# A change to a kernel

A Trainium2 kernel in Tile for eight cores. Each change is traced through the code before it is run; then its result is given, and at the end why.

## The inputs

From the reference program:

~~~python
kernel_name = 'mk_flamingo_gated_d1_seqx_r2_1efce2'
~~~

The reference program's inputs, by name, type and shape, before any split over the cores:

~~~text
x: bfloat16 [16, 100, 512]
ctx_1024: bfloat16 [16, 722, 512]
g_xattn: bfloat16 [1]
g_ffn: bfloat16 [1]
L0_xattn_w_sim: bfloat16 [1536]
L0_xattn_b_sim: bfloat16 [1]
L0_xattn_W_qv: bfloat16 [2048, 512]
L0_xattn_b_qv: bfloat16 [512]
L0_ffn_q_w: bfloat16 [512, 512]
L0_ffn_q_b: bfloat16 [512]
L0_ffn_k_w: bfloat16 [512, 256]
L0_ffn_k_b: bfloat16 [256]
L0_ffn_v_w: bfloat16 [512, 256]
L0_ffn_v_b: bfloat16 [256]
L0_ffn_o_w: bfloat16 [512, 512]
L0_ffn_o_b: bfloat16 [512]
L0_ffn_router_w: bfloat16 [512, 8]
L0_ffn_router_b: bfloat16 [8]
L0_ffn_w1: bfloat16 [8, 512, 1024]
L0_ffn_b1: bfloat16 [8, 1024]
L0_ffn_w2: bfloat16 [8, 1024, 512]
L0_ffn_b2: bfloat16 [8, 512]
~~~

## The kernel

This version passes the check below.

~~~python
import concourse.bass as bass
import concourse.tile as tile
from concourse import mybir
from concourse.kernels.custom_comms.operand import get_peer_info
from concourse.libnrt import ArmIdentity
BF = mybir.dt.bfloat16
F32 = mybir.dt.float32
AF = mybir.ActivationFunctionType
ALU = mybir.AluOpType
AX = mybir.AxisListType
ET_ = mybir.EngineType
CORES = ("core_a", "core_b", "hbm")
T = 100
L = 722
NE = 8
SOLO = 2
def input_shard_spec():
    return {"x": (CORES, None, None), "ctx_1024": (CORES, None, None)}
def kernel(tc, ins, outs):
    nc = tc.nc
    out = outs[0]
    V, S, G, P = nc.vector, nc.scalar, nc.gpsimd, nc.tensor
    D = nc.sync.dma_start
    with tc.sbuf_pool(name="sb", bufs=1) as sb, tc.psum_pool(name="ps", bufs=1) as psp:
        def t(name, shape, dt=BF):
            return sb.tile(shape, dt, name=name)
        def bank(name, shape, dt=F32):
            return psp.tile(shape, dt, name=name, tag="w", bufs=8)
        def pair(name, shape, dt=BF):
            return [t(f"{name}{b}", shape, dt) for b in range(2)]
        def row2(ap):
            return ap.rearrange("(o c) -> o c", o=1)
        ones = t("ones", [128, 512])
        V.memset(ones[:], 1.0)
        ident = t("ident", [128, 128])
        identf = t("identf", [128, 128], F32)
        mhalf = t("mhalf", [128, 1], F32)
        lastrow = t("lastrow", [T + 1, T])
        xid = t("xid", [T + 1, T])
        QBO, KBO, VBO, RBO, LW = 0, 512, 1024, 1280, 1288
        line = t("line", [128, LW])
        vaug = pair("vaug", [T, 16, 17])
        lom = t("lom", [128, 1], F32)
        pidx = t("pidx", [128, 1], mybir.dt.int32)
        E, En = pair("E", [T, L]), pair("En", [T, 768])
        x_sb = [t(f"x{b}", [T + 1, 512]) for b in range(2)]
        wline, spread = t("wline", [128, 1024]), t("spread", [128, T])
        rows = t("rows", [4, 128])
        grow = t("grow", [1, 4])
        ctx_sb = [t(f"ctx{b}", [128, 6, 512]) for b in range(2)]
        wqv = sb.tile([128, 16, 512], BF, name="wqv", tag="big")
        def load_ctx(b):
            main = ins["ctx_1024"][b, 0:640, :].rearrange("(p t) d -> p t d", t=5)
            for lo, hi in ((0, 2), (2, 4), (4, 5)):
                D(out=ctx_sb[b][:, lo:hi, :], in_=main[:, lo:hi, :])
            D(out=ctx_sb[b][0:82, 5, :], in_=ins["ctx_1024"][b, 640:722, :])
        def load_w(i):
            D(out=wqv[:, 4 * i:4 * i + 4, :], in_=ins["L0_xattn_W_qv"][512 * i:512 * i + 512, :].rearrange("(k p) n -> p k n", p=128))
        D(out=x_sb[0][0:T, :], in_=ins["x"][0])
        S.dma_start(out=wline[96:128, :], in_=row2(ins["L0_xattn_w_sim"][512:1536]).to_broadcast([32, 1024]))
        G.memset(wline[0:96, :], 0.0)
        V.memset(spread[:], 0.0)
        V.memset(spread[96:128, :], 0.03125)
        S.dma_start(out=grow[:, 0:1], in_=row2(ins["g_xattn"]))
        S.dma_start(out=grow[:, 1:2], in_=row2(ins["g_ffn"]))
        load_ctx(0)
        D(out=x_sb[1][0:T, :], in_=ins["x"][1])
        load_w(0)
        load_ctx(1)
        load_w(1)
        kwc = t("kwc", [128, 4, 256])
        D(out=kwc[:], in_=ins["L0_ffn_k_w"].rearrange("(k p) n -> p k n", p=128))
        qw = t("qw", [128, 4, 512])
        D(out=qw[:], in_=ins["L0_ffn_q_w"].rearrange("(k p) n -> p k n", p=128))
        load_w(2)
        load_w(3)
        vw = t("vw", [128, 4, 256])
        ow = t("ow", [128, 2, 512])
        rw = t("rw", [128, 4, 8])
        rows2 = t("rows2", [68, 128])
        b2_sb = t("b2_sb", [8, 512])
        def load_small():
            for u in range(2):
                D(out=line[0:1, QBO:QBO + 512].rearrange("o (h u c) -> o h u c", u=2, c=16)[:, :, u, :],
                  in_=ins["L0_ffn_q_b"].rearrange("(o h c) -> o h c", o=1, c=32)[:, :, 0:16])
                D(out=line[0:1, KBO:KBO + 512].rearrange("o (h u c) -> o h u c", u=2, c=16)[:, :, u, :],
                  in_=ins["L0_ffn_k_b"].rearrange("(o h c) -> o h c", o=1, c=16))
            D(out=vw[:], in_=ins["L0_ffn_v_w"].rearrange("(k p) n -> p k n", p=128))
            D(out=line[0:1, VBO:VBO + 256], in_=row2(ins["L0_ffn_v_b"]))
            D(out=ow[:], in_=ins["L0_ffn_o_w"][0:256, :].rearrange("(k p) n -> p k n", p=128))
            D(out=rw[:], in_=ins["L0_ffn_router_w"].rearrange("(k p) n -> p k n", p=128))
            D(out=line[0:1, RBO:RBO + 8], in_=row2(ins["L0_ffn_router_b"]))
            D(out=rows2[0:4, :], in_=ins["L0_ffn_o_b"].rearrange("(r c) -> r c", c=128))
            D(out=rows2[4:68, :], in_=ins["L0_ffn_b1"].rearrange("e (r c) -> (e r) c", c=128))
            D(out=b2_sb[:], in_=ins["L0_ffn_b2"][:, :])
        def load_expert(e, nm):
            w1 = sb.tile([128, 4, 1024], BF, name=f"w1_{nm}", tag="w1", bufs=5)
            D(out=w1[:], in_=ins["L0_ffn_w1"][e].rearrange("(k p) n -> p k n", p=128))
            w2 = sb.tile([128, 8, 512], BF, name=f"w2_{nm}", tag="w2", bufs=5)
            D(out=w2[:], in_=ins["L0_ffn_w2"][e].rearrange("(k p) n -> p k n", p=128))
            return w1, w2
        OB, B1 = 0, 4
        colsb = t("colsb", [128, 4])
        cols2 = t("cols2", [128, 68], F32)
        tg = t("tg", [128, 4], F32)
        def junk(n):
            for _ in range(n):
                pj = bank("junk", [128, 512])
                P.matmul(pj[:], lhsT=ones[:, 0:128], rhs=ones[:, 0:512], start=True, stop=True)
        def ln_stats(src, nm):
            st = t(f"st_{nm}", [T, 6], F32)
            mv = t(f"mv_{nm}", [T, 2], F32)
            V.bn_stats(out=st[:], in_=src)
            V.bn_aggr(out=mv[:], in_=st[:])
            rs = t(f"rs_{nm}", [T, 1], F32)
            V.tensor_scalar(out=rs[:], in0=mv[:, 1:2], scalar1=1e-5, scalar2=None, op0=ALU.add)
            G.tensor_tensor(out=rs[:], in0=rs[:], in1=mhalf[0:T, :], op=ALU.pow)
            return mv, rs
        encT, encST, encG, hqT, ehqT, ehcT, hsT = (pair(n, [128, 4, T]) for n in ("encT", "encST", "encG", "hqT", "ehqT", "ehcT", "hsT"))
        enc = pair("enc", [T, 512])
        encS = [sb.tile([T, 512], BF, name=f"encS{b}", tag=f"rowA{b}") for b in range(2)]
        eu = [sb.tile([T, 512], BF, name=f"eu{b}", tag=f"rowB{b}") for b in range(2)]
        ctxT = pair("ctxT", [128, 4, L])
        nm, m, rinv, r = (pair(n, [T, 1], F32) for n in ("nm", "m", "rinv", "r"))
        nmh, rsum = pair("nmh", [T, 2], F32), pair("rsum", [T, 2], F32)
        ET = pair("ET", [128, 6, T])
        sims = [[None] * 2 for _ in range(2)]
        ys, x2s, bases, hss, lnx, pw, phs, phcs, pcs = ([None] * 2 for _ in range(9))
        rb = pair("rb", [T, 128], F32)
        ecol = pair("ecol", [T, 1])
        def w_bcast():
            for i in range(2):
                pw[i] = bank(f"pw{i}", [T, 512])
                P.matmul(pw[i][:], lhsT=spread[:], rhs=wline[:, (1 - i) * 512:(2 - i) * 512], start=True, stop=True)
        def stats_x(b):
            lnx[b] = ln_stats(x_sb[b][0:T, :], f"x{b}")
        def do_eu(b):
            V.scalar_tensor_tensor(out=eu[b][:], in0=x_sb[b][0:T, :], scalar=lnx[b][0][:, 0:1], in1=pw[0][:], op0=ALU.subtract, op1=ALU.mult)
        def do_encS(b):
            V.scalar_tensor_tensor(out=encS[b][:], in0=eu[b][:], scalar=lnx[b][1][:], in1=pw[1][:], op0=ALU.mult, op1=ALU.add)
        def do_enc(b):
            mv, rs = lnx[b]
            V.tensor_scalar(out=enc[b][:], in0=x_sb[b][0:T, :], scalar1=mv[:, 0:1], scalar2=rs[:], op0=ALU.subtract, op1=ALU.mult)
        def row_tr(src, dst, nm_):
            pt = bank(nm_, [128, 4, T], BF)
            for k in range(4):
                P.transpose(pt[:, k, :], src[:, k * 128:(k + 1) * 128], ident[0:T, 0:T])
            S.copy(out=dst[:], in_=pt[:])
            return pt
        def enc_gate(b):
            V.tensor_scalar(out=encG[b][:], in0=encT[b][:], scalar1=tg[:, 0:1], scalar2=None, op0=ALU.mult)
        def ctx_tr(b, q):
            pc = bank(f"ctxp{b}_{q}", [128, 4, 256], BF)
            for tt in (2 * q, 2 * q + 1):
                n = 128 if tt < 5 else 82
                o = (tt % 2) * 128
                for k in range(4):
                    P.transpose(pc[:, k, o:o + n], ctx_sb[b][0:n, tt, k * 128:(k + 1) * 128], ident[0:n, 0:n])
            return pc
        def ctx_ev(b, q, pc, op, k0, k1):
            wdt = 256 if q < 2 else 210
            op(out=ctxT[b][:, k0:k1, q * 256:q * 256 + wdt], in_=pc[:, k0:k1, 0:wdt])
        def sim_mm(b, h):
            sims[b][h] = bank(f"sim{b}{h}", [T, 361])
            for k in range(4):
                P.matmul(sims[b][h][:], lhsT=encST[b][:, k, :], rhs=ctxT[b][:, k, h * 361:(h + 1) * 361], start=k == 0, stop=k == 3)
            V.tensor_reduce(out=nmh[b][:, h:h + 1], in_=sims[b][h][:], axis=AX.X, op=ALU.max, negate=True)
        def soft(b):
            V.tensor_tensor(out=nm[b][:], in0=nmh[b][:, 0:1], in1=nmh[b][:, 1:2], op=ALU.min)
            for u in range(2):
                S.activation(out=E[b][:, u * 361:(u + 1) * 361], in_=sims[b][u][:], func=AF.Exp, bias=nm[b][:], accum_out=rsum[b][:, u:u + 1])
        def soft2(b):
            V.tensor_tensor(out=rinv[b][:], in0=rsum[b][:, 0:1], in1=rsum[b][:, 1:2], op=ALU.add)
            V.reciprocal(out=rinv[b][:], in_=rinv[b][:])
            V.tensor_scalar(out=En[b][:, 0:L], in0=E[b][:], scalar1=rinv[b][:], scalar2=None, op0=ALU.mult)
        def et_mm(b):
            pe = bank(f"ETp{b}", [128, 6, T], BF)
            for tt in range(6):
                P.transpose(pe[:, tt, :], En[b][:, tt * 128:tt * 128 + 128], ident[0:T, 0:T])
            V.tensor_copy(out=ET[b][:, 0:3, :], in_=pe[:, 0:3, :])
            S.copy(out=ET[b][:, 3:6, :], in_=pe[:, 3:6, :])
        def hq_mm(b):
            ph = bank(f"hqp{b}", [128, 4, T])
            for k in range(4):
                for tt in range(6):
                    n = 128 if tt < 5 else 82
                    P.matmul(ph[:, k, :], lhsT=ctx_sb[b][0:n, tt, k * 128:(k + 1) * 128], rhs=ET[b][0:n, tt, :], start=tt == 0, stop=tt == 5)
            S.activation(out=hqT[b][:], in_=ph[:], func=AF.Copy, scale=tg[:, 0:1])
            V.tensor_tensor(out=ehqT[b][:], in0=ph[:], in1=encG[b][:], op=ALU.mult)
        def r_mm(b):
            pr = bank(f"rt{b}", [T, 1])
            for k in range(4):
                P.matmul(pr[:], lhsT=encT[b][:, k, :], rhs=colsb[:, k:k + 1], start=k == 0, stop=k == 3)
            V.tensor_scalar(out=m[b][:], in0=nm[b][:], scalar1=-1.0, scalar2=tg[0:T, 2:3], op0=ALU.mult, op1=ALU.add)
            V.tensor_tensor(out=r[b][:], in0=pr[:], in1=m[b][:], op=ALU.add)
            G.tensor_copy(out=rb[b][:], in_=r[b][:].to_broadcast([T, 128]))
        def prow_mm(b):
            prow = bank(f"rrow{b}", [128, T])
            P.matmul(prow[:], lhsT=rb[b][:], rhs=identf[0:T, 0:T], start=True, stop=True)
            nR = t(f"nR{b}", [128, 1], F32)
            V.tensor_reduce(out=nR[:], in_=prow[:], axis=AX.X, op=ALU.max, negate=True)
            S.activation(out=ecol[b][:], in_=r[b][:], func=AF.Exp, bias=nR[0:T, :])
        def hc_mm(b):
            phc = bank(f"hcp{b}", [128, 5])
            for k in range(4):
                P.matmul(phc[:, k:k + 1], lhsT=enc[b][:, k * 128:(k + 1) * 128], rhs=ecol[b][:], start=True, stop=True)
            P.matmul(phc[:, 4:5], lhsT=ones[0:T, 0:128], rhs=ecol[b][:], start=True, stop=True)
            rS = t(f"rS{b}", [128, 1], F32)
            V.reciprocal(out=rS[:], in_=phc[:, 4:5])
            hc = t(f"hc{b}", [128, 4], F32)
            V.tensor_scalar(out=hc[:], in0=phc[:, 0:4], scalar1=rS[:], scalar2=None, op0=ALU.mult)
            G.tensor_tensor(out=ehcT[b][:], in0=encG[b][:], in1=hc[:].unsqueeze(2).to_broadcast([128, 4, T]), op=ALU.mult)
        def y_part(b, part, kidx, stop=False, ks=range(4)):
            for k in ks:
                P.matmul(ys[b][:], lhsT=part[b][:, k, :], rhs=wqv[:, kidx + k, :], start=False, stop=stop and k == 3)
        def y_begin(b):
            ys[b] = bank(f"y{b}", [T, 512])
            P.matmul(ys[b][:], lhsT=xid[:], rhs=x_sb[b][:], start=True, stop=False)
            y_part(b, encG, 0)
        def x2_ln(b):
            mv, rs = ln_stats(ys[b][:], f"y{b}")
            hs = sb.tile([T, 512], BF, name=f"hs{b}", tag=f"rowB{b}")
            for u in range(2):
                c = slice(u * 256, u * 256 + 256)
                V.tensor_scalar(out=hs[:, c], in0=ys[b][:, c], scalar1=mv[:, 0:1], scalar2=rs[:], op0=ALU.subtract, op1=ALU.mult)
            x2s[b], hss[b] = (mv, rs), hs
        def base_coef(b):
            mv, rs = x2s[b]
            ab = t(f"ab{b}", [T, 2], F32)
            G.tensor_tensor(out=ab[:, 1:2], in0=rs[:], in1=tg[0:T, 1:2], op=ALU.mult)
            G.tensor_scalar(out=ab[:, 0:1], in0=ab[:, 1:2], scalar1=1.0, scalar2=None, op0=ALU.add)
            G.tensor_tensor(out=ab[:, 1:2], in0=ab[:, 1:2], in1=mv[:, 0:1], op=ALU.mult)
            G.tensor_scalar(out=ab[:, 1:2], in0=ab[:, 1:2], scalar1=-1.0, scalar2=None, op0=ALU.mult)
            x2s[b] = ab
        def base_op(b):
            ab = x2s[b]
            base = t(f"base{b}", [T, 512], F32)
            S.activation(out=base[:], in_=ys[b][:], func=AF.Identity, scale=ab[:, 0:1], bias=ab[:, 1:2])
            bases[b] = base
        qd = qw[:].rearrange("p k (h u c) -> p k h u c", u=2, c=16)
        kd = t("kd", [128, 4, 16, 2, 16])
        QT, KT, mT = pair("QT", [128, 4, T]), pair("KT", [128, 4, T]), t("mT", [128, 4, 2, T])
        aoT = pair("aoT", [128, 2, T])
        nm16 = pair("nm16_", [T, 4, 4])
        psts, EA, aon = ([[None] * 4 for _ in range(2)] for _ in range(3))
        def dup():
            for u in range(2):
                if u:
                    G.tensor_copy(out=qd[:, :, :, 1, :], in_=qd[:, :, :, 0, :])
                G.tensor_copy(out=kd[:, :, :, u, :], in_=kwc[:].rearrange("p k (h c) -> p k h c", c=16))
        def hs_tr(b):
            pt = bank(f"hsp{b}", [128, 4, T], BF)
            for k in range(4):
                P.transpose(pt[:, k, :], hss[b][:, k * 128:(k + 1) * 128], ident[0:T, 0:T])
            S.copy(out=hsT[b][:], in_=pt[:])
        def q_mm(b):
            pq = bank(f"pq{b}", [128, 4, T])
            for tt in range(4):
                P.matmul(pq[:, tt], lhsT=line[:, QBO + tt * 128:QBO + (tt + 1) * 128], rhs=ones[:, 0:T], start=True, stop=False)
                for k in range(4):
                    P.matmul(pq[:, tt], lhsT=qd[:, k, 4 * tt:4 * tt + 4].rearrange("p h u c -> p (h u c)"), rhs=hsT[b][:, k, :], start=False, stop=k == 3)
            qhi = t(f"qhi{b}", [128, 4, T])
            S.copy(out=qhi[:], in_=pq[:])
            V.scalar_tensor_tensor(out=QT[b][:], in0=qhi[:], scalar=lom[:], in1=pq[:], op0=ALU.mult, op1=ALU.add)
        def k_mm(b):
            pk = bank(f"pk{b}", [128, 4, T])
            for tt in range(4):
                P.matmul(pk[:, tt], lhsT=line[:, KBO + tt * 128:KBO + (tt + 1) * 128], rhs=ones[:, 0:T], start=True, stop=False)
                for k in range(4):
                    P.matmul(pk[:, tt], lhsT=kd[:, k, 4 * tt:4 * tt + 4].rearrange("p h u c -> p (h u c)"), rhs=hsT[b][:, k, :], start=False, stop=k == 3)
            S.copy(out=KT[b][:], in_=pk[:])
        def v_mm(b):
            pv = bank(f"pv{b}", [T, 256])
            P.matmul(pv[:], lhsT=ones[:, 0:T], rhs=line[:, VBO:VBO + 256], start=True, stop=False)
            for k in range(4):
                P.matmul(pv[:], lhsT=hsT[b][:, k, :], rhs=vw[:, k, :], start=False, stop=k == 3)
            S.copy(out=vaug[b][:, :, 0:16], in_=pv[:].rearrange("p (h c) -> p h c", c=16))
        def s_mm(b, a):
            psn = bank(f"S{b}{a}", [T, 4, T])
            for tt in range(4):
                P.matmul(psn[:, tt, :], lhsT=QT[b][32 * a:32 * a + 32, tt, :], rhs=KT[b][32 * a:32 * a + 32, tt, :], start=True, stop=True)
            V.tensor_reduce(out=nm16[b][:, a, :], in_=psn[:], axis=AX.X, op=ALU.max, negate=True)
        def st_mm(b, a):
            pst = bank(f"ST{b}{a}", [T, 4, T])
            psts[b][a] = pst
            for tt in range(4):
                P.matmul(pst[:, tt, :], lhsT=KT[b][32 * a:32 * a + 32, tt, :], rhs=QT[b][32 * a:32 * a + 32, tt, :], start=tt == 0, stop=False, skip_group_check=True)
        last_exp = [None]
        def mx_mm(b, a):
            pst = psts[b][a]
            for tt in range(4):
                P.matmul(pst[:, tt, :], lhsT=nm16[b][:, a, tt:tt + 1].to_broadcast([T, T]), rhs=ident[0:T, 0:T], start=False, stop=tt == 3, skip_group_check=True)
            EA[b][a] = t(f"EA{b}{a}", [T, 4, T])
            last_exp[0] = S.activation(out=EA[b][a][:], in_=pst[:], func=AF.Exp, scale=0.25)
        def av_mm(b):
            pao = bank(f"ao{b}", [T, 16, 17])
            for a in range(4):
                for tt in range(4):
                    h = 4 * tt + a
                    P.matmul(pao[:, h, :], lhsT=EA[b][a][:, tt, :], rhs=vaug[b][:, h, :], start=True, stop=True)
            rec = t(f"rec{b}", [T, 16], F32)
            V.reciprocal(out=rec[:], in_=pao[:, :, 16])
            aon[b] = t(f"aon{b}", [T, 256])
            V.tensor_tensor(out=aon[b][:].rearrange("p (h c) -> p h c", c=16), in0=pao[:, :, 0:16], in1=rec[:].unsqueeze(2).to_broadcast([T, 16, 16]), op=ALU.mult)
        def ao_tr(b):
            pa = bank(f"aoTp{b}", [128, 2, T], BF)
            for k in range(2):
                P.transpose(pa[:, k, :], aon[b][:, k * 128:(k + 1) * 128], ident[0:T, 0:T])
            V.tensor_copy(out=aoT[b][:], in_=pa[:])
        def pm_mm(b):
            for hf in range(2):
                pm = bank(f"pm{b}{hf}", [128, 2, T])
                for u in range(2):
                    tt = 2 * hf + u
                    for k in range(2):
                        P.matmul(pm[:, u], lhsT=ow[:, k, tt * 128:(tt + 1) * 128], rhs=aoT[b][:, k, :], start=k == 0, stop=k == 1)
                for u in range(2):
                    tt = 2 * hf + u
                    if hf == 0:
                        S.activation(out=mT[:, tt, b, :], in_=pm[:, u], func=AF.Identity, bias=cols2[:, OB + tt:OB + tt + 1])
                    else:
                        V.tensor_scalar(out=mT[:, tt, b, :], in0=pm[:, u], scalar1=cols2[:, OB + tt:OB + tt + 1], scalar2=None, op0=ALU.add)
        comb = pair("comb", [T, 8])
        cb = t("cb", [128, 8, 2, T])
        combT = pair("combT", [8, T])
        def router(b):
            pl = bank(f"pl{b}", [T, 8])
            P.matmul(pl[:], lhsT=ones[:, 0:T], rhs=line[:, RBO:RBO + 8], start=True, stop=False)
            for k in range(4):
                P.matmul(pl[:], lhsT=mT[:, k, b, :], rhs=rw[:, k, :], start=False, stop=k == 3)
            top, ex, msk, den = (t(f"{n}{b}", [T, 8], F32) for n in ("top", "ex", "msk", "den"))
            zs, sm, hm = (t(f"{n}{b}", [T, 1], F32) for n in ("zs", "sm", "hm"))
            V.max(out=top[:], in_=pl[:])
            V.tensor_scalar(out=hm[:], in0=top[:, 0:1], scalar1=-0.5, scalar2=None, op0=ALU.mult)
            S.activation(out=ex[:], in_=pl[:], func=AF.Tanh, scale=0.5, bias=hm[:])
            V.tensor_scalar(out=den[:], in0=ex[:], scalar1=-1.0, scalar2=1.0, op0=ALU.mult, op1=ALU.add)
            V.reciprocal(out=den[:], in_=den[:])
            V.scalar_tensor_tensor(out=ex[:], in0=ex[:], scalar=1.0, in1=den[:], op0=ALU.add, op1=ALU.mult, accum_out=zs[:])
            V.scalar_tensor_tensor(out=msk[:], in0=pl[:], scalar=top[:, 1:2], in1=ex[:], op0=ALU.is_ge, op1=ALU.mult, accum_out=sm[:])
            V.scalar_tensor_tensor(out=sm[:], in0=zs[:], scalar=1e-8, in1=sm[:], op0=ALU.mult, op1=ALU.add)
            V.reciprocal(out=sm[:], in_=sm[:])
            V.tensor_scalar(out=comb[b][:], in0=msk[:], scalar1=sm[:], scalar2=None, op0=ALU.mult)
        def cb_mm(b, e0):
            pcb = bank(f"pcb{b}{e0}", [128, 4, T])
            for u in range(4):
                P.matmul(pcb[:, u, :], lhsT=comb[b][:, e0 + u:e0 + u + 1].to_broadcast([T, 128]), rhs=ident[0:T, 0:T], start=True, stop=True)
            V.tensor_copy(out=cb[:, e0:e0 + 4, b, :], in_=pcb[:])
        def combt_mm(b):
            pct = bank(f"pct{b}", [8, T], BF)
            P.transpose(pct[:], comb[b][:], ident[0:T, 0:T])
            V.tensor_copy(out=combT[b][:], in_=pct[:])
        accs = {}
        begun = [False, False]
        def acc_mm(b, dt_, lhsT, rhs, stop):
            P.matmul(accs[b][:, dt_ * T:(dt_ + 1) * T], lhsT=lhsT, rhs=rhs, start=not begun[b], stop=stop, skip_group_check=True)
            begun[b] = True
        def b2_mm(b):
            for dt_ in range(4):
                acc_mm(b, dt_, b2_sb[:, dt_ * 128:(dt_ + 1) * 128], combT[b][:], False)
        pend = []
        def drain_one(last=()):
            w2, f, hw, bs = pend.pop(0)
            for b in bs:
                for dt_ in range(4):
                    acc_mm(b, dt_, w2[:, f, dt_ * 128:(dt_ + 1) * 128], hw[:, b - bs[0], :], b in last)
        def h1_mm(nm_, w1, e, f, bs):
            nb = len(bs)
            p1 = bank(f"h{nm_}_{f}", [128, nb, T])
            for k in range(4):
                P.matmul(p1[:], lhsT=w1[:, k, f * 128:(f + 1) * 128], rhs=mT[:, k, bs[0]:bs[0] + nb, :], start=k == 0, stop=k == 3)
            g1 = sb.tile([128, 2, T], BF, name=f"g{nm_}_{f}", tag="g1", bufs=12)
            if True:
                S.activation(out=g1[:, 0:nb, :], in_=p1[:], func=AF.Gelu, bias=cols2[:, B1 + e * 8 + f:B1 + e * 8 + f + 1])
            return g1
        def hw_op(nm_, w2, e, f, bs, g1):
            nb = len(bs)
            hw = sb.tile([128, 2, T], BF, name=f"hw{nm_}_{f}", tag="hw", bufs=12)
            V.tensor_tensor(out=hw[:, 0:nb, :], in0=g1[:, 0:nb, :], in1=cb[:, e, bs[0]:bs[0] + nb, :], op=ALU.mult)
            pend.append((w2, f, hw, bs))
        mine = [None] * 2
        def finish(b):
            moA, moB = t(f"moA{b}", [128, 2, T]), t(f"moB{b}", [128, 2, T])
            V.tensor_copy(out=moA[:].rearrange("p a t -> p (a t)"), in_=accs[b][:, 0:200])
            S.copy(out=moB[:].rearrange("p a t -> p (a t)"), in_=accs[b][:, 200:400])
            po = bank(f"po{b}", [T, 512], BF)
            mine[b] = sb.tile([T, 512], BF, name=f"mine{b}", tag=f"rowA{b}")
            for k in range(4):
                P.transpose(po[:, k * 128:(k + 1) * 128], (moA, moB)[k // 2][:, k % 2, :], ident[:])
            V.scalar_tensor_tensor(out=mine[b][:], in0=po[:], scalar=tg[0:T, 3:4], in1=bases[b][:], op0=ALU.mult, op1=ALU.add)
        with tc.manual_schedule(engines={ET_.PE, ET_.Pool, ET_.DVE, ET_.Activation}):
            V.memset(ident[:], 0.0)
            V.memset(identf[:], 0.0)
            V.memset(mhalf[:], -0.5)
            for idt in (ident, identf):
                G.affine_select(out=idt[:], in_=idt[:], compare_op=ALU.not_equal, fill=1.0, base=0,
                                pattern=[[-1, 128]], channel_multiplier=1)
            G.dma_start(out=grow[:, 2:3], in_=row2(ins["L0_xattn_b_sim"]))
            for b in range(2):
                G.dma_start(out=x_sb[b][T:T + 1, :], in_=row2(ins["L0_xattn_b_qv"]))
            junk(4)
            w_bcast()
            stats_x(0)
            do_eu(0)
            do_encS(0)
            c0 = ctx_tr(0, 0)
            ctx_ev(0, 0, c0, S.copy, 0, 4)
            c1 = ctx_tr(0, 1)
            do_enc(0)
            pg = bank("gp", [128, 3])
            P.matmul(pg[:], lhsT=ones[0:1, 0:128], rhs=grow[:, 0:3], start=True, stop=True)
            S.activation(out=tg[:, 0:2], in_=pg[:, 0:2], func=AF.Tanh)
            S.copy(out=tg[:, 2:3], in_=pg[:, 2:3])
            row_tr(encS[0], encST[0], "encSp0")
            ctx_ev(0, 1, c1, V.tensor_copy, 0, 4)
            c2 = ctx_tr(0, 2)
            ctx_ev(0, 2, c2, V.tensor_copy, 0, 2)
            ctx_ev(0, 2, c2, S.copy, 2, 4)
            pe0 = row_tr(enc[0], encT[0], "encp0")
            S.activation(out=encG[0][:], in_=pe0[:], func=AF.Copy, scale=tg[:, 0:1])
            G.dma_start(out=rows[:], in_=ins["L0_xattn_w_sim"][0:512].rearrange("(r c) -> r c", c=128))
            G.memset(lastrow[:], 0.0)
            G.affine_select(out=lastrow[:], in_=lastrow[:], compare_op=ALU.is_gt, fill=1.0, base=T, pattern=[[0, T]], channel_multiplier=-1)
            G.tensor_scalar(out=lastrow[:], in0=lastrow[:], scalar1=tg[0:T + 1, 0:1], scalar2=None, op0=ALU.mult)
            G.tensor_tensor(out=xid[:], in0=lastrow[:], in1=ident[0:T + 1, 0:T], op=ALU.add)
            sim_mm(0, 0)
            stats_x(1)
            sim_mm(0, 1)
            c0 = ctx_tr(1, 0)
            ctx_ev(1, 0, c0, S.copy, 2, 4)
            soft(0)
            ctx_ev(1, 0, c0, V.tensor_copy, 0, 2)
            do_eu(1)
            do_encS(1)
            for b in range(2):
                G.memset(En[b][:, L:768], 0.0)
            G.memset(line[:], 0.0)
            load_small()
            ws = {e: load_expert(e, e) for e in range(NE)}
            G.iota(pidx[:], pattern=[[0, 1]], base=0, channel_multiplier=1)
            for b in range(2):
                G.memset(vaug[b][:], 1.0)
            G.tensor_scalar(out=tg[:, 3:4], in0=tg[:, 1:2], scalar1=0.3, scalar2=None, op0=ALU.mult)
            y_begin(0)
            c1 = ctx_tr(1, 1)
            ctx_ev(1, 1, c1, S.copy, 0, 4)
            c2 = ctx_tr(1, 2)
            row_tr(encS[1], encST[1], "encSp1")
            soft2(0)
            ctx_ev(1, 2, c2, V.tensor_copy, 0, 2)
            ctx_ev(1, 2, c2, S.copy, 2, 4)
            do_enc(1)
            et_mm(0)
            colp = bank("colp", [128, 4], BF)
            P.transpose(colp[:], rows[:], ident[0:4, 0:4])
            V.tensor_copy(out=colsb[:], in_=colp[:])
            r_mm(0)
            pe1 = row_tr(enc[1], encT[1], "encp1")
            enc_gate(1)
            sim_mm(1, 0)
            sim_mm(1, 1)
            prow_mm(0)
            hq_mm(0)
            soft(1)
            hc_mm(0)
            V.tensor_scalar(out=pidx[:], in0=pidx[:], scalar1=4, scalar2=1, op0=ALU.logical_shift_right, op1=ALU.bitwise_and)
            V.tensor_copy(out=lom[:], in_=pidx[:])
            V.tensor_scalar(out=lom[:], in0=lom[:], scalar1=-1.0, scalar2=None, op0=ALU.mult)
            y_begin(1)
            r_mm(1)
            soft2(1)
            dup()
            y_part(0, hqT, 4)
            et_mm(1)
            prow_mm(1)
            y_part(0, ehqT, 8)
            hq_mm(1)
            y_part(0, ehcT, 12, True)
            hc_mm(1)
            x2_ln(0)
            y_part(1, hqT, 4)
            y_part(1, ehqT, 8)
            y_part(1, ehcT, 12, True, range(2))
            hs_tr(0)
            y_part(1, ehcT, 12, True, range(2, 4))
            base_coef(0)
            x2_ln(1)
            q_mm(0)
            k_mm(0)
            base_coef(1)
            v_mm(0)
            hs_tr(1)
            base_op(0)
            for a in range(4):
                s_mm(0, a)
            q_mm(1)
            base_op(1)
            colp2 = bank("colp2", [128, 68], BF)
            P.transpose(colp2[:], rows2[:], ident[0:68, 0:68])
            V.tensor_copy(out=cols2[:], in_=colp2[:])
            st_mm(0, 0)
            st_mm(0, 1)
            k_mm(1)
            mx_mm(0, 0)
            mx_mm(0, 1)
            st_mm(0, 2)
            st_mm(0, 3)
            mx_mm(0, 2)
            mx_mm(0, 3)
            v_mm(1)
            s_mm(1, 0)
            s_mm(1, 1)
            av_mm(0)
            s_mm(1, 2)
            s_mm(1, 3)
            st_mm(1, 0)
            st_mm(1, 1)
            mx_mm(1, 0)
            mx_mm(1, 1)
            st_mm(1, 2)
            st_mm(1, 3)
            mx_mm(1, 2)
            mx_mm(1, 3)
            ao_tr(0)
            pm_mm(0)
            av_mm(1)
            router(0)
            for b in range(2):
                accs[b] = bank(f"acc{b}", [128, 4 * T])
            side = [lambda: None, lambda: ao_tr(1), lambda: None, lambda: pm_mm(1), lambda: None, lambda: router(1), lambda: (cb_mm(0, 0), cb_mm(0, 4)),  lambda: None, lambda: None, lambda: None,
                    lambda: combt_mm(0), lambda: None, lambda: None, lambda: (cb_mm(1, 0), cb_mm(1, 4), combt_mm(1)), lambda: b2_mm(0), lambda: b2_mm(1)]
            LAG = 9
            todo = [(e, f, (b,)) for b in range(2) for e in range(SOLO) for f in range(8)]
            todo += [(e, f, (0, 1)) for e in range(SOLO, NE - 1) for f in range(8)]
            todo += [(NE - 1, f, (b,)) for b in range(2) for f in range(8)]
            wait = []
            last = {0: len(todo) - 9, 1: len(todo) - 1}
            done = 0
            for i in range(len(todo) + LAG):
                if i < len(todo):
                    e, f, bs = todo[i]
                    wait.append((f"{e}b{bs[0]}", ws[e][1], e, f, bs, h1_mm(f"{e}b{bs[0]}", ws[e][0], e, f, bs)))
                if side:
                    side.pop(0)()
                if i >= 8:
                    while wait:
                        hw_op(*wait.pop(0))
                if i >= LAG:
                    drain_one(tuple(b for b in range(2) if last[b] == done))
                    if done == last[0]:
                        finish(0)
                    done += 1
            finish(1)
        every = sb.tile([T, 2, 8, 512], BF, name="every", tag="big")
        place = {a.logical: a.pa for a in (ArmIdentity(k, n=128) for k in range(128))}
        rows_out = out.rearrange("(r b) t d -> t b r d", r=8)
        with tc.collective(replica_groups=[list(range(8))], shared_outs=[every[:]], sems=2) as cc:
            cc.wait_entry_barrier(synchronizes=[every[:]])
            for arm in tc.SwitchCoreId([ET_.Pool, ET_.SP], n=128):
                rk = arm.logical % 8
                dst = place[arm.logical - rk]
                if rk:
                    peer = get_peer_info(arm.pa, dst)
                    for b in range(2):
                        cc.remote_dma(every[:, b, rk, :], mine[b][:], remote_sem=cc.sems[b], pid=peer.peer_pid,
                                      routing_id=peer.peer_routing_id, dma_engine_mask=peer.peer_dma_mask)
                else:
                    n = sum(bin(get_peer_info(place[arm.logical + q], dst).peer_dma_mask).count("1") for q in range(1, 8))
                    for b in range(2):
                        D(out=rows_out[:, b, 0:1], in_=mine[b][:].unsqueeze(1))
                        cc.wait_inc(cc.sems[b], n, acquire=[every[:, b]], block_collective=True)
                        D(out=rows_out[:, b, 1:8], in_=every[:, b, 1:8, :])
~~~

## The check

Each version is built for the chip and then run in the instruction-level simulator with its race detector on. The run must end, and the outputs must be finite and agree with the reference within bounds. A version can fail by a data race, a semaphore race, a deadlock, NaN or inf, wrong values, a read of memory that it has not written, or a refusal by the build. The simulator fills memory that was never written with NaN and refuses most reads of bytes that still belong to an earlier tile. Tile gives a tile its slot at its first write; tiles of one tag take their slots in the order in which the code first writes them, while other ready work may be reordered; a deadlock over slots is found when the kernel is built. The race detector takes semaphore waits and drains, with what follows from them, as order. Queue order serves between TensorE's matmuls and transposes, except in the row-tile case below; on another engine it does not order a compute instruction's write after an earlier compute instruction's read, whatever the distance. It also counts as data races, when nothing orders them, two engines on one PSUM bank and 32-partition quadrant, reads included; two matmuls from different row tiles of one tiling mode into one bank and quadrant; and two Pool instructions in which different Q7 cores both read or both write the same 16 partitions, the cores being counted from each operand's start partition. A wait on an engine's compute instruction covers its earlier compute instructions. Most reads of SBUF or PSUM bytes last written under another tensor's name are refused, padding included.

## Change 1, to the kernel above

~~~diff
--- before.py
+++ after.py
@@ -120,7 +120,7 @@
         enc = pair("enc", [T, 512])
         encS = [sb.tile([T, 512], BF, name=f"encS{b}", tag=f"rowA{b}") for b in range(2)]
         eu = [sb.tile([T, 512], BF, name=f"eu{b}", tag=f"rowB{b}") for b in range(2)]
-        ctxT = pair("ctxT", [128, 4, L])
+        ctxT = [sb.tile([128, 4, L], BF, name=f"ctxT{b}", tag=f"ctxT{b}") for b in range(2)]
         nm, m, rinv, r = (pair(n, [T, 1], F32) for n in ("nm", "m", "rinv", "r"))
         nmh, rsum = pair("nmh", [T, 2], F32), pair("rsum", [T, 2], F32)
         ET = pair("ET", [128, 6, T])
@@ -240,6 +240,10 @@
         qd = qw[:].rearrange("p k (h u c) -> p k h u c", u=2, c=16)
         kd = t("kd", [128, 4, 16, 2, 16])
         QT, KT, mT = pair("QT", [128, 4, T]), pair("KT", [128, 4, T]), t("mT", [128, 4, 2, T])
+        QM = [None] * 2
+        def qm_zero(b):
+            QM[b] = sb.tile([128, 4, 4, T], BF, name=f"QM{b}", tag=f"ctxT{b}")
+            G.memset(QM[b][:], 0.0)
         aoT = pair("aoT", [128, 2, T])
         nm16 = pair("nm16_", [T, 4, 4])
         psts, EA, aon = ([[None] * 4 for _ in range(2)] for _ in range(3))
@@ -262,6 +266,8 @@
             qhi = t(f"qhi{b}", [128, 4, T])
             S.copy(out=qhi[:], in_=pq[:])
             V.scalar_tensor_tensor(out=QT[b][:], in0=qhi[:], scalar=lom[:], in1=pq[:], op0=ALU.mult, op1=ALU.add)
+            for a in range(4):
+                (V.tensor_copy if a < 3 else G.tensor_copy)(out=QM[b][32 * a:32 * a + 32, :, a, :], in_=QT[b][32 * a:32 * a + 32, :, :])
         def k_mm(b):
             pk = bank(f"pk{b}", [128, 4, T])
             for tt in range(4):
@@ -275,29 +281,27 @@
             for k in range(4):
                 P.matmul(pv[:], lhsT=hsT[b][:, k, :], rhs=vw[:, k, :], start=False, stop=k == 3)
             S.copy(out=vaug[b][:, :, 0:16], in_=pv[:].rearrange("p (h c) -> p h c", c=16))
-        def s_mm(b, a):
-            psn = bank(f"S{b}{a}", [T, 4, T])
-            for tt in range(4):
-                P.matmul(psn[:, tt, :], lhsT=QT[b][32 * a:32 * a + 32, tt, :], rhs=KT[b][32 * a:32 * a + 32, tt, :], start=True, stop=True)
-            V.tensor_reduce(out=nm16[b][:, a, :], in_=psn[:], axis=AX.X, op=ALU.max, negate=True)
-        def st_mm(b, a):
-            pst = bank(f"ST{b}{a}", [T, 4, T])
-            psts[b][a] = pst
-            for tt in range(4):
-                P.matmul(pst[:, tt, :], lhsT=KT[b][32 * a:32 * a + 32, tt, :], rhs=QT[b][32 * a:32 * a + 32, tt, :], start=tt == 0, stop=False, skip_group_check=True)
-        last_exp = [None]
-        def mx_mm(b, a):
-            pst = psts[b][a]
-            for tt in range(4):
-                P.matmul(pst[:, tt, :], lhsT=nm16[b][:, a, tt:tt + 1].to_broadcast([T, T]), rhs=ident[0:T, 0:T], start=False, stop=tt == 3, skip_group_check=True)
-            EA[b][a] = t(f"EA{b}{a}", [T, 4, T])
-            last_exp[0] = S.activation(out=EA[b][a][:], in_=pst[:], func=AF.Exp, scale=0.25)
+        def s_mm(b, tt):
+            psn = bank(f"S{b}{tt}", [T, 4, T])
+            for a in range(4):
+                P.matmul(psn[:, a, :], lhsT=QM[b][:, tt, a, :], rhs=KT[b][:, tt, :], start=True, stop=True)
+            V.tensor_reduce(out=nm16[b][:, tt, :], in_=psn[:], axis=AX.X, op=ALU.max, negate=True)
+        def st_mm(b, tt):
+            pst = bank(f"ST{b}{tt}", [T, 4, T])
+            psts[b][tt] = pst
+            P.matmul(pst[:], lhsT=KT[b][:, tt, :], rhs=QM[b][:, tt], start=True, stop=False, skip_group_check=True)
+        def mx_mm(b, tt):
+            pst = psts[b][tt]
+            for a in range(4):
+                P.matmul(pst[:, a, :], lhsT=nm16[b][:, tt, a:a + 1].to_broadcast([T, T]), rhs=ident[0:T, 0:T], start=False, stop=a == 3, skip_group_check=True)
+            EA[b][tt] = t(f"EA{b}{tt}", [T, 4, T])
+            S.activation(out=EA[b][tt][:], in_=pst[:], func=AF.Exp, scale=0.25)
         def av_mm(b):
             pao = bank(f"ao{b}", [T, 16, 17])
-            for a in range(4):
-                for tt in range(4):
+            for tt in range(4):
+                for a in range(4):
                     h = 4 * tt + a
-                    P.matmul(pao[:, h, :], lhsT=EA[b][a][:, tt, :], rhs=vaug[b][:, h, :], start=True, stop=True)
+                    P.matmul(pao[:, h, :], lhsT=EA[b][tt][:, a, :], rhs=vaug[b][:, h, :], start=True, stop=True)
             rec = t(f"rec{b}", [T, 16], F32)
             V.reciprocal(out=rec[:], in_=pao[:, :, 16])
             aon[b] = t(f"aon{b}", [T, 256])
@@ -316,14 +320,14 @@
                         P.matmul(pm[:, u], lhsT=ow[:, k, tt * 128:(tt + 1) * 128], rhs=aoT[b][:, k, :], start=k == 0, stop=k == 1)
                 for u in range(2):
                     tt = 2 * hf + u
-                    if hf == 0:
+                    if hf == 1 and b == 0:
                         S.activation(out=mT[:, tt, b, :], in_=pm[:, u], func=AF.Identity, bias=cols2[:, OB + tt:OB + tt + 1])
                     else:
                         V.tensor_scalar(out=mT[:, tt, b, :], in0=pm[:, u], scalar1=cols2[:, OB + tt:OB + tt + 1], scalar2=None, op0=ALU.add)
         comb = pair("comb", [T, 8])
         cb = t("cb", [128, 8, 2, T])
         combT = pair("combT", [8, T])
-        def router(b):
+        def router(b, aside=None):
             pl = bank(f"pl{b}", [T, 8])
             P.matmul(pl[:], lhsT=ones[:, 0:T], rhs=line[:, RBO:RBO + 8], start=True, stop=False)
             for k in range(4):
@@ -333,6 +337,8 @@
             V.max(out=top[:], in_=pl[:])
             V.tensor_scalar(out=hm[:], in0=top[:, 0:1], scalar1=-0.5, scalar2=None, op0=ALU.mult)
             S.activation(out=ex[:], in_=pl[:], func=AF.Tanh, scale=0.5, bias=hm[:])
+            if aside:
+                aside()
             V.tensor_scalar(out=den[:], in0=ex[:], scalar1=-1.0, scalar2=1.0, op0=ALU.mult, op1=ALU.add)
             V.reciprocal(out=den[:], in_=den[:])
             V.scalar_tensor_tensor(out=ex[:], in0=ex[:], scalar=1.0, in1=den[:], op0=ALU.add, op1=ALU.mult, accum_out=zs[:])
@@ -344,7 +350,7 @@
             pcb = bank(f"pcb{b}{e0}", [128, 4, T])
             for u in range(4):
                 P.matmul(pcb[:, u, :], lhsT=comb[b][:, e0 + u:e0 + u + 1].to_broadcast([T, 128]), rhs=ident[0:T, 0:T], start=True, stop=True)
-            V.tensor_copy(out=cb[:, e0:e0 + 4, b, :], in_=pcb[:])
+            (S.copy if e0 else V.tensor_copy)(out=cb[:, e0:e0 + 4, b, :], in_=pcb[:])
         def combt_mm(b):
             pct = bank(f"pct{b}", [8, T], BF)
             P.transpose(pct[:], comb[b][:], ident[0:T, 0:T])
@@ -368,13 +374,13 @@
             p1 = bank(f"h{nm_}_{f}", [128, nb, T])
             for k in range(4):
                 P.matmul(p1[:], lhsT=w1[:, k, f * 128:(f + 1) * 128], rhs=mT[:, k, bs[0]:bs[0] + nb, :], start=k == 0, stop=k == 3)
-            g1 = sb.tile([128, 2, T], BF, name=f"g{nm_}_{f}", tag="g1", bufs=12)
+            g1 = sb.tile([128, 2, T], BF, name=f"g{nm_}_{f}", tag="g1", bufs=13)
             if True:
                 S.activation(out=g1[:, 0:nb, :], in_=p1[:], func=AF.Gelu, bias=cols2[:, B1 + e * 8 + f:B1 + e * 8 + f + 1])
             return g1
         def hw_op(nm_, w2, e, f, bs, g1):
             nb = len(bs)
-            hw = sb.tile([128, 2, T], BF, name=f"hw{nm_}_{f}", tag="hw", bufs=12)
+            hw = sb.tile([128, 2, T], BF, name=f"hw{nm_}_{f}", tag="hw", bufs=13)
             V.tensor_tensor(out=hw[:, 0:nb, :], in0=g1[:, 0:nb, :], in1=cb[:, e, bs[0]:bs[0] + nb, :], op=ALU.mult)
             pend.append((w2, f, hw, bs))
         mine = [None] * 2
@@ -387,6 +393,7 @@
             for k in range(4):
                 P.transpose(po[:, k * 128:(k + 1) * 128], (moA, moB)[k // 2][:, k % 2, :], ident[:])
             V.scalar_tensor_tensor(out=mine[b][:], in0=po[:], scalar=tg[0:T, 3:4], in1=bases[b][:], op0=ALU.mult, op1=ALU.add)
+        dmy = t("dmy", [1, 1])
         with tc.manual_schedule(engines={ET_.PE, ET_.Pool, ET_.DVE, ET_.Activation}):
             V.memset(ident[:], 0.0)
             V.memset(identf[:], 0.0)
@@ -468,7 +475,9 @@
             y_begin(1)
             r_mm(1)
             soft2(1)
+            qm_zero(0)
             dup()
+            qm_zero(1)
             y_part(0, hqT, 4)
             et_mm(1)
             prow_mm(1)
@@ -520,15 +529,16 @@
             st_mm(1, 3)
             mx_mm(1, 2)
             mx_mm(1, 3)
+            S.activation(out=dmy[:], in_=EA[1][3][0:1, 0, 0:1], func=AF.Gelu)
             ao_tr(0)
             pm_mm(0)
             av_mm(1)
-            router(0)
+            router(0, lambda: ao_tr(1))
             for b in range(2):
                 accs[b] = bank(f"acc{b}", [128, 4 * T])
-            side = [lambda: None, lambda: ao_tr(1), lambda: None, lambda: pm_mm(1), lambda: None, lambda: router(1), lambda: (cb_mm(0, 0), cb_mm(0, 4)),  lambda: None, lambda: None, lambda: None,
-                    lambda: combt_mm(0), lambda: None, lambda: None, lambda: (cb_mm(1, 0), cb_mm(1, 4), combt_mm(1)), lambda: b2_mm(0), lambda: b2_mm(1)]
-            LAG = 9
+            side = {2: lambda: pm_mm(1), 7: lambda: cb_mm(0, 0), 8: lambda: router(1), 13: lambda: (cb_mm(0, 4), combt_mm(0)),
+                    18: lambda: cb_mm(1, 0), 22: lambda: cb_mm(1, 4), 24: lambda: combt_mm(1), 27: lambda: b2_mm(0), 28: lambda: b2_mm(1)}
+            LAG = 10
             todo = [(e, f, (b,)) for b in range(2) for e in range(SOLO) for f in range(8)]
             todo += [(e, f, (0, 1)) for e in range(SOLO, NE - 1) for f in range(8)]
             todo += [(NE - 1, f, (b,)) for b in range(2) for f in range(8)]
@@ -539,11 +549,10 @@
                 if i < len(todo):
                     e, f, bs = todo[i]
                     wait.append((f"{e}b{bs[0]}", ws[e][1], e, f, bs, h1_mm(f"{e}b{bs[0]}", ws[e][0], e, f, bs)))
-                if side:
-                    side.pop(0)()
-                if i >= 8:
-                    while wait:
-                        hw_op(*wait.pop(0))
+                if i in side:
+                    side[i]()
+                while wait and (len(wait) > 8 or i >= len(todo)):
+                    hw_op(*wait.pop(0))
                 if i >= LAG:
                     drain_one(tuple(b for b in range(2) if last[b] == done))
                     if done == last[0]:
~~~

### Trace

1. Hunks in order.
- `ctxT` gets tags `ctxT0`/`ctxT1`.
- `qm_zero` puts `QM{b}` [128,4,4,100] bf16 under those tags with a Pool memset.
- `q_mm` gains four 32-partition copies QT→QM: three on DVE, and a=3 on Pool.
- `s_mm`/`st_mm`/`mx_mm`/`av_mm` are indexed by tt, `s_mm`/`st_mm` with 128-row contractions. `last_exp` goes.
- `pm_mm` moves its evacuations. `router` gains `aside`. `cb_mm` uses ScalarE for e0=4.
- g1 and hw go from 12 to 13 buffers. `dmy` and a Gelu on it are new.
- `side` becomes a dict, LAG becomes 10, and the `hw_op` pacing changes.

2. Slot reuse. `ctxT` holds 4·722·2 = 5776 B and QM holds 3200 B, so the slot suffices. The last ctxT reads are `sim_mm(0, 1)` and `sim_mm(1, 1)`, both before `soft2(1)`, after which `qm_zero(0)` stands. The memset covers all 3200 bytes under QM's own name, so the PE reads no stale bytes. Pool waiting there for PE closes no cycle, since `sim_mm(1, 1)` needs only work issued earlier.

3. Attention algebra. `st_mm` has lhsT `KT[b][:, tt, :]` [128,100] and rhs `QM[b][:, tt]` [128,400]. It writes 400 fp32 columns, 1600 B, in one bank. Plane a of QM is non-zero only on partitions 32a..32a+31, so each column block is the old 32-row product. `mx_mm` adds `nm16[b][:, tt, a:a + 1]` through the identity with start=False, after one start=True over the whole tile. That gives nm[query] on every key row, matching `nm16[b][:, tt, :]` reduced from `psn[:, a, :]`. `av_mm` uses h = 4·tt + a with `EA[b][tt][:, a, :]`, which is the same head. The values agree, and the 32-row row tiles are gone.

4. Loop pacing. `todo` is 32 + 40 + 16 = 88 long. At i=8 `wait` has 9 items, so hw_op 0 runs; `cb_mm(0, 0)` was written at i=7. At i=10 pend holds 0, 1, 2 and drain 0 runs. At i=16 `h1_mm` first reads `mT[:, :, 1]`, written by `pm_mm(1)` at i=2. At i=24 hw_op 16 reads cb e=0, b=1, written at i=18. At i=40 hw_op 32 (e=2, both b) finds both planes. e=4 first occurs at todo 48, i=56, after i=13 and i=22. acc1 begins at i=26 with drain 16, and `b2_mm(1)` at i=28 adds. From i=88 all of `wait` empties, and i=97 drains 87. `last[0]` = 79 is b=0's last item. The pacing closes.

5. Buffers. g1 number i reuses number i−13, read by hw_op at i−5. hw number n reuses n−13, long drained. In PSUM, `acc0` and `acc1` take two of eight slots at their first writes, and the other tiles of the loop are released by evacuations printed just after them. `router(0, lambda: ao_tr(1))` issues its transposes after the pl matmuls and its DVE copy before `den`; `aon[1]` came from `av_mm(1)` earlier. No cycle appears.

6. Space. The large terms: w1 and w2 81920, wqv/every 16384, ctx 12288, ctxT 11552, the seven pairs 11200, EA 6400. With the remaining large named tiles at the old g1/hw counts the sum is 208480. cols2 adds 288, the small 32-byte-padded tiles including dmy about 2016, the growth of g1 and hw 800, and other padding about 752. That is 212336 of about 212,800 (about 208 KiB). It fits narrowly.

7. Operands. The DVE copies start at partitions 0, 32 and 64, with input and output in one quadrant. The Pool copy has only SBUF operands. `S.copy` from pcb to bf16 SBUF is legal. `dmy` reads EA[1][3], written by the Exp just before it, and nothing reads dmy.

8. Pool copy against the memset of the same bytes. `G.memset(QM[b][:], 0.0)` starts at partition 0, so its core 6 writes 96..111. `QM[b][96:128]` starts at 96, so by the check's counting core 0 writes 96..111. Is a wait between them? For b=0, `q_mm(0)` reads `qd`, written by `dup()` after the memset. PE waits for that, then the DVE op writes QT, and the Pool copy waits on it. That chain covers the memset. For b=1, `y_part(1, ehcT, ...)` waits on the Pool op in `hc_mm(1)`, issued after the memset. It reaches `q_mm(1)` through `x2_ln(1)` and `hs_tr(1)`. This pair closes.

9. Pool copy against its Pool neighbours. Before it comes the pow of `x2_ln(1)`. DVE consumes that rs for hs[1] before the QT op on its own queue, and the copy waits on the QT op, so earlier Pool work is covered. After it, in code order `q_mm(0)`, `k_mm(0)`, `base_coef(1)`, the next Pool instruction is `G.tensor_tensor(out=ab[:, 1:2], in0=rs[:], in1=tg[0:T, 1:2], ...)` on 100 partitions from 0. There core 6 reads and writes 96..99. Its inputs are rs[1] and mv[1], finished before the copy, and an old tg. None of them leads back to the QM0 copy, so no data dependency orders the two. The copy's core 0 reads and writes 96..111.

10. Does this count, the bytes being different? The check names two Pool instructions whose different cores both read or both write the same 16 partitions. Two reads never conflict over values, so the wording concerns partitions rather than bytes. The Trainium skill's GPSIMD reference says consecutive Pool instructions are no barrier between the Q7 cores, so core 6 may begin the next one while core 0 still copies. Before the change, every Pool compute operand printed started at partition 0, so core k always served the same 16 partitions.

11. The second copy. `q_mm(1)` issues the b=1 copy after `base_coef(1)`. Its QT wait reaches `hs_tr(1)` and `base_op(0)`, which needs only ab[0]. `base_op(1)`, which consumes ab[1], comes later. So the last ab[1] instruction and this copy are likewise not tied by any printed consumer, unless waits inside the queue tie them.

12. Weighing. Values, space, slots and pacing hold. The one place that looks exposed is the a=3 copy on Pool starting at partition 96, which no data dependency orders with `base_coef(1)`. It rests on reading the check's Pool clause by partitions; by bytes the version would pass. The forecast is a data race on the Pool cores, with moderate confidence.

Verdict before the run: it fails with a data race (chance of passing: 40 in 100).

### Result

The version passed the check.

## Why change 1 passed

A near version read memory that it had not written, or went out of bounds:

~~~text
concourse.bass_interp.WorkerFailure: Worker process crashed during simulation: 3 (exit code 1), 4 (exit code 1), 5 (exit code 1), 6 (exit code 1), 7 (exit code 1), 8 (exit code 1)
Worker 3 raised RuntimeError: Attempt to read data for sbuf tensor cb_209 (id: 92) accessed memory that's uninitialized
(The other workers' errors are in this exception's `raised`, and on stderr.)
~~~

From that version to this one:

~~~diff
--- before.py
+++ after.py
@@ -552,7 +552,6 @@
                 if i in side:
                     side[i]()
-                if i >= 9:
-                    while wait:
-                        hw_op(*wait.pop(0))
+                while wait and (len(wait) > 8 or i >= len(todo)):
+                    hw_op(*wait.pop(0))
                 if i >= LAG:
                     drain_one(tuple(b for b in range(2) if last[b] == done))
~~~

The likeliest break is the combine weights in `cb`. `hw_op` reads `cb[:, e, ...]`, and `side` now writes the plane for e=0, b=1 only at trip 18, through `cb_mm(1, 0)`. Item 16 of `todo` is e=0, b=1.

`while wait and (len(wait) > 8 or i >= len(todo))` keeps eight items back, so item n reaches `hw_op` at trip n+8 (the last eight all at trip 88). Item 16 is read at trip 24, after the write at 18. Item 32 (e=2, both b) is read at trip 40, after the writes at trips 7 and 18, and item 48 (e=4) at trip 56, after those at trips 13 and 22.

The near version had `if i >= 9` and `while wait`. Trip 9 emptied the list, and each later item was taken in its own trip. Item 16 was then read at trip 16, two trips before its write. Its message says a read of `cb_209` found uninitialized memory. The message names no item, but by the printed code items 16 and 17, both e=0, b=1, are the only ones that this version read in a trip before the write.

The check refuses most reads of unwritten bytes, such as this one of `cb`, and in this kernel Tile can make a read wait only for a write traced before it. Draining still matches the new pacing: with `LAG = 10`, hw n is drained at trip n+10.

The trace in hindsight. Steps 9 to 12 ended in a race that the run did not report. Step 10 held that the clause "concerns partitions rather than bytes", steps 9 and 11 took the Pool copy to `QM[b][96:128]` and `base_coef(1)` as unordered, and step 12 let that decide. The two instructions share no bytes: one reads QT and writes QM, the other reads rs and tg and writes ab. The run reported no race. It does not show whether the clause needs common bytes or whether a wait in the queue ordered the pair, and it settles nothing about the chip.

Step 9 rightly named only the first instruction of `base_coef(1)`, but it listed mv[1] among that instruction's inputs, which only the third reads. Step 12 widened the exposure to all of `base_coef(1)`: the next `G.tensor_scalar` reads the `ab` that the first wrote, so a wait on the first covers the copy too. The pair that does share bytes, memset and copy, was closed correctly in step 8.

Step 4 traced the real risk correctly: item 16 at trip 24 against the write at 18. Step 12 should have ranked that as the riskiest access and rested on it. Step 6 itemises only part of its base, but the printed tile shapes do add up to 208480; its other padding comes to 768 rather than 752, which still fits.

To carry over. When producers in a side schedule are delayed, compute for each consumer the trip at which it is issued and compare it with the trip of its producer's write. For a Pool operand that starts away from partition 0, trace the waits to every Pool neighbour on the same partitions, the pair that shares bytes first.
